# A change to a kernel

A Trainium2 kernel in raw Bass. Each change is traced through the code before it is run; then its result is given, and at the end why.

## The inputs

From the reference program:

~~~python
kernel_name = 'mk_perceiver_d1_seqx_r2_679ff5'
~~~

The reference program's inputs, by name, type and shape:

~~~text
x: float32 [16, 64, 512]
ctx_1024: float32 [16, 1601, 512]
L0_xattn_w_q: float32 [512, 512]
L0_xattn_w_kv: float32 [512, 64]
L0_xattn_w_concat: float32 [512, 512]
L0_attn_W_in: float32 [2112, 512]
L0_attn_dw_weight: float32 [1024, 4]
L0_attn_dw_bias: float32 [1024]
L0_attn_W_bc: float32 [4096, 1024]
L0_attn_W_out: float32 [512, 1024]
L0_attn_skip: float32 [1024]
L0_attn_A_log: float32 [32, 32]
L0_attn_dt_bias: float32 [32]
L0_ffn_prototypes: float32 [32, 512]
L0_ffn_B: float32 [32, 16, 512]
L0_ffn_A: float32 [32, 512, 16]
L0_ffn_bias: float32 [32, 512]
L0_ffn_temp: float32 []
~~~

## The kernel

This version passes the check below. Parts that the changes do not touch are left out, as marked.

~~~python
import numpy as np
import concourse.bass as bass
from concourse import mybir
from contextlib import ExitStack
F32 = mybir.dt.float32
F16 = mybir.dt.float16
U32 = mybir.dt.uint32
ALU = mybir.AluOpType
ACT = mybir.ActivationFunctionType
AX = mybir.AxisListType
P = 128
B, T, D = 16, 64, 512
TOK = B * T
NKEY = 1601
H, DH = 16, 32
DC = D // P
KT = -(-NKEY // P)
BLK = [(0, 401)] + [(401 + 400 * i, 400) for i in range(3)]
DI, SH, SN = 1024, 32, 32
VC = DI // P
NG = 8
HT = TOK // 2
HB = B // 2
PG = 2
NPASS = NG // PG
CS = 2
ST = T // CS
HS = HB * CS
NS = PG * HS
NP, RK = 32, 16
XS, WS = 16.0, 256.0
UNS = 1.0 / (XS * WS)
QB = (2, 3, 6, 7)
MS = 256.0
SC = 1.0 / (XS * XS * DH ** 0.5)
EPS = 1e-5
CH = D * D // P
HCHUNKS = 2 + 2 * NG + 2 + 2
NCHUNK = 4 + HCHUNKS
SEQ = [0, 1] + 2 * list(range(2, 2 + HCHUNKS)) + [2 + HCHUNKS, 3 + HCHUNKS]
FIRST, PIECES = 4, 2 * NCHUNK
ITEMS = 36
V_STEP = 2
DS, AS = 4096.0, 16.0
EARLY = ST // 4
LOG1P = [(-1.0) ** (k + 1) / k for k in range(1, 9)]
def wait(eng, sem, n):
    if isinstance(n, int) and n <= 0:
        return
    eng.wait_ge(sem, n)
def build(nc, x_in, ctx_in, w_in, wkv_in, wp_in, proto_in, protot_in, bias_in, conv_in, dwb_in, skip_in, alog_in,
          dtb_in, temp_in, out):
    es = ExitStack()
    with es:
        def sb(name, shape, dt=F32):
            return es.enter_context(nc.sbuf_tensor(name, shape, dt))
        def sem(name):
            return es.enter_context(nc.semaphore(name))
        x = sb("x", [P, 8, D])
        ident = sb("ident", [P, P])
        ones = sb("ones", [P, P])
        head_ones = sb("head_ones", [P, P])
        causal = sb("causal", [P, T])
        wkv = sb("wkv", [P, DC, 2 * DH])
        wp = sb("wp", [P, DC, 64])
        wph, wpl = sb("wph", [P, DC, 64], F16), sb("wpl", [P, DC, 64], F16)
# ... lines 67 to 82 left out
        io = sb("io", [P, NP])
        rstd = sb("rstd", [P, 8])
        wst = sb("wst", [P, 2, CH // 2])
        wh, wl = sb("wh", [P, 2, CH], F16), sb("wl", [P, 2, CH], F16)
        words = 39900
        arena = sb("arena", [P, words])
        cursor = [0]
        def carve(n, dt=F32):
            a = cursor[0]
            cursor[0] += n
            assert cursor[0] <= words, cursor
            v = arena[:, a:a + n]
            return v if dt == F32 else v.bitcast(dt)
        ctx = [carve(DC * NKEY).rearrange("p (c k) -> p c k", c=DC) for _ in range(2)]
        qs = carve(B * H * T // 2, F16)
        ks = [carve(802, F16) for _ in range(2)]
        vt = carve(1602)
        vv = [carve(KT * DH).rearrange("p (k n) -> p k n", k=KT) for _ in range(2)]
        pr = [carve(2 * 512) for _ in range(2)]
        oth = carve(DC * TOK // 2, F16).rearrange("p (c t) -> p c t", c=DC)
        otl = carve(DC * TOK // 2, F16).rearrange("p (c t) -> p c t", c=DC)
        rl = carve(DC * T).rearrange("p (c t) -> p c t", c=DC)
        on = [carve(DC * T).rearrange("p (c t) -> p c t", c=DC) for _ in range(2)]
        mxp = carve(8 * 4).rearrange("p (i k) -> p i k", i=8)
        mx = carve(8)
        eye8 = carve(8 * P)[0:8, :].rearrange("p (i n) -> p i n", i=8)
        xn_a = carve(2 * D).rearrange("p (u d) -> p u d", u=2)
        cursor[0] = DC * NKEY
        xah = carve(DC * TOK // 2, F16).rearrange("p (c t) -> p c t", c=DC)
        xal = carve(DC * TOK // 2, F16).rearrange("p (c t) -> p c t", c=DC)
        cursor[0] = 0
        xbh = carve(DC * HT // 2, F16).rearrange("p (c t) -> p c t", c=DC)
        xbl = carve(DC * HT // 2, F16).rearrange("p (c t) -> p c t", c=DC)
        val = carve(VC * HT).rearrange("p (v t) -> p v t", v=VC)
        vh = carve(VC * HT // 2, F16).rearrange("p (v t) -> p v t", v=VC)
        vl = carve(VC * HT // 2, F16).rearrange("p (v t) -> p v t", v=VC)
        ut0 = cursor[0]
# ... lines 120 to 168 left out
        hl = carve(2 * DC * P // 2, F16).rearrange("p (u c t) -> p u c t", u=2, c=DC)
        ps = es.enter_context(nc.psum_tensor("ps", [P, 8, 512], F32))
        w16 = nc.dram_tensor("w16", (NCHUNK, 2, P, CH), F16, kind="Internal").ap()
        s_x = [sem("x_first_half_loaded"), sem("x_second_half_loaded")]
        s_wkv, s_small, s_proto = sem("wkv_loaded"), sem("small_loaded"), sem("proto_loaded")
        s_late = sem("proto_rows_loaded")
        s_ctx = [sem("ctx0_loaded"), sem("ctx1_loaded")]
        s_wld = [sem("weight_piece0_loaded"), sem("weight_piece1_loaded")]
        s_wout = [sem("split_piece0_stored"), sem("split_piece1_stored")]
        s_w16 = [sem("split_chunk0_loaded"), sem("split_chunk1_loaded")]
        s_whi, s_wsc, s_wlo = sem("weight_hi"), sem("weight_scaled"), sem("weight_lo")
        s_pool, s_dve, s_act = sem("pool_step"), sem("dve_step"), sem("act_step")
        s_const, s_cdve, s_cact = sem("pool_constants"), sem("dve_constants"), sem("act_constants")
        ln_sems = [[sem(f"ln{k}_{n}") for n in ("var", "std", "xn", "tr", "hi", "lo")] for k in range(6)]
        s_q, s_qhi, s_qlo = sem("q_products"), sem("q_hi"), sem("q_lo")
        s_item, s_itemfree, s_khi = sem("item_ready"), sem("item_used"), sem("k_hi")
        s_mx, s_s2, s_exp, s_pv = sem("maxima"), sem("scores"), sem("probs"), sem("probs_used")
        s_pvfree = sem("sums_read")
        s_rl = sem("reciprocals")
        s_oh, s_ol, s_y, s_x1 = sem("attn_hi"), sem("attn_lo"), sem("concat_products"), sem("x1")
        s_vp, s_cv, s_silu = sem("value_products"), sem("conv_done"), sem("value_f32")
        s_vhi, s_vlo = sem("value_hi"), sem("value_lo")
        s_ut, s_utc = sem("value_transposed"), sem("ut_ready")
        s_pp, s_pe1, s_pdr = sem("param_products"), sem("param_exp"), sem("dt_k_ready")
        s_bc, s_bcc = sem("coef_broadcast"), sem("coef_ready")
        s_rec = sem("recurrence_step")
        s_bp, s_raw = sem("bc_products"), sem("bc_copied")
        s_sq, s_ss, s_lg, s_rn = sem("bc_squared"), sem("sum_of_squares"), sem("norm_log"), sem("norm_ready")
        s_cm, s_pdz = sem("conv_last_tap"), sem("params_zeroed")
        s_normed, s_drive = sem("bc_normed"), sem("b_with_dt")
        s_det, s_dinv = sem("determinant"), sem("inverse_determinant")
        s_bt, s_k, s_kk, s_yp, s_yv = sem("b_ready"), sem("kernel_products"), sem("kernel_masked"), sem("y_products"), sem("y_ready")
        s_ct = sem("c_ready")
        s_kh, s_ye = sem("kernels_of_two_heads"), sem("y_of_even_batches")
        s_gp, s_gs, s_gy, s_ghi, s_glo = sem("gate_products"), sem("gate_silu"), sem("gated"), sem("gated_hi"), sem("gated_lo")
        s_oq, s_op, s_xo = sem("out_first_half"), sem("out_products"), sem("x2")
        s_xx, s_pb = sem("x_squares"), sem("p2_broadcast")
        s_xp, s_d2, s_sqd, s_dif, s_e, s_wn = sem("proto_products"), sem("dist2"), sem("dist"), sem("dist_shift"), sem("weights_exp"), sem("router_ready")
        s_iota = sem("iota")
        s_wtt, s_wt = sem("router_transposed"), sem("router_t")
        s_hp, s_hw, s_ht, s_hhi, s_hlo = sem("h_products"), sem("h_weighted"), sem("h_transposed"), sem("h_hi"), sem("h_lo")
        s_fp, s_fo, s_out = sem("ffn_products"), sem("x3"), sem("out_stored")
        LN = [(xn_a, (0, 1)), (xn_a, (4, 5)), (xn_b, (6, 7)), (xn_b, (6, 7)), (xn_c, (4, 5)), (xn_c, (0, 1))]
        block = es.enter_context(nc.Block())
        def chunk_at(half, n):
            return 2 + half * HCHUNKS + n
        def chunk_used(s):
            if s < 2:
                return (s_q, s_y)[s], 8
            half, n = divmod(s - 2, HCHUNKS)
            if half == 2:
                return (s_hp, s_fp)[n], 8
            if n < 2:
                return s_vp, 8 * half + 4 * (n + 1)
            if n < 2 + 2 * NG:
                return s_bp, 4 * NG * half + 2 * (n - 1)
            if n < 4 + 2 * NG:
                return s_gp, 8 * half + 4 * (n - 1 - 2 * NG)
            return (s_oq, s_op)[n - 4 - 2 * NG], 4 * (half + 1)
        def weights_there(pe, s):
            if s < 2:
                pe.wait_ge(s_wlo, 2 * (s + 1))
            else:
                pe.wait_ge(s_w16[s % 2], 32 * (s // 2))
        def split3(pairs):
            (ah, al), (bh, bl) = pairs
            return [(ah, bh), (ah, bl), (al, bh)]
        @block.sync
        def _(sp):
            for t in range(8):
                sp.dma_start(x[:, t, :], x_in[t]).then_inc(s_x[t // 4], 16)
            def weight_piece(q):
                wait(sp, s_wlo, q - 1)
                sp.dma_start(wst[:, q % 2, :], w_in[q // 2, :, (q % 2) * (CH // 2):(q % 2 + 1) * (CH // 2)]
                             ).then_inc(s_wld[q % 2], 16)
            def split_out(q):
                c, r = divmod(q, 2)
                cols = slice(r * (CH // 2), (r + 1) * (CH // 2))
                sp.wait_ge(s_wlo, q + 1)
                sp.dma_start(w16[c, 0, :, cols], wh[:, 0, cols]).then_inc(s_wout[r], 16)
                sp.dma_start(w16[c, 1, :, cols], wl[:, 0, cols]).then_inc(s_wout[r], 16)
# ... lines 250 to 263 left out
            def split_some(n):
                for q in range(*n):
                    split_out(q)
                    if q + 2 < PIECES:
                        weight_piece(q + 2)
# ... lines 269 to 289 left out
        def _(pool):
            n = [0]
            def link(ins):
                n[0] += 1
                ins.then_inc(s_pool, 1)
                pool.wait_ge(s_pool, n[0])
            nc.gpsimd.iota(io[:, :], pattern=[[1, NP]], base=0, channel_multiplier=0,
                           allow_small_or_imprecise_dtypes=True).then_inc(s_iota, 1)
            pool.wait_ge(s_iota, 1)
            link(nc.gpsimd.memset(ident[:, :], 0.0))
# ... lines 300 to 312 left out
            for q in range(PIECES):
# ... lines 314 to 320 left out
                elif q >= FIRST:
                    pool.wait_ge(s_wout[r], 32 * (c - 2))
                nc.gpsimd.tensor_scalar(wh[:, d, lo], st, WS, 0.0, ALU.mult, ALU.add).then_inc(s_whi, 1)
                pool.wait_ge(s_whi, q + 1)
                nc.gpsimd.tensor_scalar(st, st, WS, 0.0, ALU.mult, ALU.add).then_inc(s_wsc, 1)
                pool.wait_ge(s_wsc, q + 1)
                nc.gpsimd.tensor_tensor(wl[:, d, lo], st, wh[:, d, lo], ALU.subtract).then_inc(s_wlo, 1)
# ... lines 328 to 332 left out
        def _(pe):
            mm = nc.tensor.matmul
            def bank(b):
                return ps[:, b, :]
            def layer_norm(k):
                var, stdd, xnr, tr, hi, lo = ln_sems[k]
                xn, banks = LN[k]
                for i in range(4):
                    pe.wait_ge(xnr, i + 1)
                    wait(pe, hi, i - 1)
                    wait(pe, lo, i - 1)
                    for c in range(DC):
                        last = nc.tensor.transpose(bank(banks[i % 2])[:, c * P:(c + 1) * P],
                                                   xn[:, i % 2, c * P:(c + 1) * P], ident[:, :])
                    last.then_inc(tr, 1)
            pe.wait_ge(s_const, 4)
            layer_norm(0)
            W = wh[:, 0, :].rearrange("p (c n) -> p c n", c=DC), wl[:, 0, :].rearrange("p (c n) -> p c n", c=DC)
            weights_there(pe, 0)
            for u in range(8):
# ... lines 353 to 359 left out
                for a, b in ((W[0], xah), (W[0], xal), (W[1], xah)):
                    for c in range(DC):
                        last = mm(bank(QB[m])[:, :], a[:, c, m * P:(m + 1) * P], b[:, c, n2 * HT:(n2 + 1) * HT],
                                  start=(k == 0), stop=(k == 3 * DC - 1))
                        k += 1
                last.then_inc(s_q, 1)
            def item_bank(b, p):
                wait(pe, s_itemfree, ITEMS * b + p - 2)
                return bank(5 + p % 3)
            def kv(b, u, p, first):
                if p == 0:
                    pe.wait_ge(s_ctx[u], first)
                o = item_bank(b, p)
                for c in range(DC):
                    for r in range(2):
                        k0, n = BLK[2 * p + r]
                        last = mm(o[64 * r:64 * r + 64, 0:n], wkv[:, c, :], ctx[u][:, c, k0:k0 + n],
                                  start=(c == 0), stop=(c == DC - 1))
                last.then_inc(s_item, 1)
            def v_there(b):
                item_bank(b, 2)
                wait(pe, s_khi, 4 * (b + 1))
            def v_turn(b):
                o = bank(7)
                for kt in range(KT):
                    nk = min(P, NKEY - kt * P)
                    last = nc.tensor.transpose(o[0:nk, 32 * kt:32 * kt + 32], vt[96:128, kt * P:kt * P + nk],
                                               ident[96:128, 96:128])
                last.then_inc(s_item, 1)
            def s1(b, u, i, part):
                for blk in (2 * part, 2 * part + 1):
                    k0, n = BLK[blk]
                    o = item_bank(b, 3 + 4 * i + blk)
                    if i == 0 and blk == 0:
                        wait(pe, s_itemfree, ITEMS * b + 2)
                    mm(o[:, 0:n], qs[0:96, bass.ds(b * 1024 + i * P, P)], ks[u][0:96, k0:k0 + n],
                       start=True, stop=True).then_inc(s_item, 1)
            def turn_max(b):
                o = item_bank(b, 35)
                wait(pe, s_mx, b + 1)
                nc.tensor.transpose(o[0:8, 0:P], mx, ident[:, :]).then_inc(s_item, 1)
            def prepare(b, u, kt, first, product):
                if kt < 2:
                    kv(b, u, kt, first)
                if V_STEP < kt <= V_STEP + 8:
                    s1(b, u, kt - V_STEP - 1, 0)
                product()
                if V_STEP < kt <= V_STEP + 8:
                    s1(b, u, kt - V_STEP - 1, 1)
                if kt == V_STEP + 9:
                    turn_max(b)
            def s2(b, u, kt):
                k = KT * b + kt
                s = (KT * u + kt) % 2
                nk = min(P, NKEY - kt * P)
                wait(pe, s_exp, k - 1)
                if kt == 0:
                    wait(pe, s_itemfree, ITEMS * (b + 1))
                for q in range(2):
                    last = mm(ps[0:nk, 2 * s + q, :], ks[u][0:104, kt * P:kt * P + nk],
                              qs[0:104, bass.ds(b * 1024 + q * 512, 512)], start=True, stop=True)
                last.then_inc(s_s2, 1)
            def pv(b, u, kt):
                k = KT * b + kt
                s = (KT * u + kt) % 2
                nk = min(P, NKEY - kt * P)
                wait(pe, s_exp, k + 1)
                if kt == 0:
                    wait(pe, s_pvfree, b)
                for k, a in enumerate((vv[u][0:nk, kt, :], ones[0:nk, 0:DH])):
                    for j in range(4):
                        last = mm(ps[32 * j:32 * j + 32, 4, 256 * k:256 * k + 256].rearrange("p (c t) -> p c t", c=DC), a,
                                  pr[s][0:nk, :].rearrange("p (c j t) -> p c j t", c=DC, j=4)[:, :, j, :],
                                  start=(kt == 0 and k == 0), stop=(kt == KT - 1 and k == 1))
                last.then_inc(s_pv, 1)
            def batch(b, u, nxt):
                s2(b, u, 0)
                for kt in range(KT):
                    turn = nxt is not None and kt == V_STEP + 1
                    if turn:
                        v_there(b + 1)
                    if kt + 1 < KT:
                        s2(b, u, kt + 1)
                    if turn:
                        v_turn(b + 1)
                    if nxt is not None:
                        prepare(b + 1, 1 - u, kt, nxt, lambda: pv(b, u, kt))
                    else:
                        pv(b, u, kt)
            pe.wait_ge(s_wkv, 16)
            wait(pe, s_qlo, 8)
            for kt in range(KT):
                if kt == V_STEP + 1:
                    v_there(0)
                    v_turn(0)
                prepare(0, 0, kt, 16, lambda: None)
            batch(0, 0, 16)
            batch(1, 1, 32)
# ... lines 458 to 464 left out
            for t in range(8):
# ... lines 466 to 469 left out
                for a, b in ((oth, Wc[0]), (oth, Wc[1]), (otl, Wc[0])):
                    for c in range(DC):
                        last = mm(bank(t % 2), a[:, c, t * P:(t + 1) * P], b[:, c, :],
                                  start=(k == 0), stop=(k == 3 * DC - 1))
                        k += 1
                last.then_inc(s_y, 1)
            def wide(half, n, v, dst, done):
# ... lines 477 to 483 left out
                for a, b in ((hi, xbh), (hi, xbl), (lo, xbh)):
                    for c in range(DC):
                        last = mm(dst, a[:, c, cols], b[:, c, :], start=(k == 0), stop=(k == 3 * DC - 1))
                        k += 1
                last.then_inc(done, 1)
            def params(hf):
                layer_norm(2 + hf)
                pe.wait_ge(ln_sems[2 + hf][4], 4)
                pe.wait_ge(ln_sems[2 + hf][5], 4)
                pe.wait_ge(s_cact, 2)
                pe.wait_ge(s_cdve, 4)
                k = 0
                for a, b in ((wph, xbh), (wph, xbl), (wpl, xbh)):
                    for c in range(DC):
                        last = mm(ps[0:64, 4, :], a[:, c, :], b[:, c, :], start=(k == 0), stop=(k == 3 * DC - 1))
                        k += 1
                last.then_inc(s_pp, 1)
            def spread(hf, p, m, o):
                wait(pe, s_bcc, 3 * PG * (NPASS * hf + p) + m - 1)
                g, j = divmod(m, 3)
                c0 = (PG * p + g) * P
                mm(o, (sel_a, sel_1, sel_1)[j][0:96, c0:c0 + P], pd[0:96, j % 2, :], start=True, stop=True).then_inc(s_bc, 1)
            def first_spread(hf):
                wait(pe, s_pdr, hf + 1)
                for m in range(3 * PG):
                    spread(hf, 0, m, bank(6 + m % 2))
            pe.wait_ge(s_x1, 8)
            params(0)
            for hf in range(2):
# ... lines 513 to 521 left out
                for n in range(8):
                    vq, bp = divmod(n, 4)
                    pe.wait_ge(s_silu, 8 * hf + 4 * vq + 4)
                    wait(pe, s_utc, 8 * hf + n - 1)
                    for c in range(4):
                        last = nc.tensor.transpose(bank(6 + n % 2)[:, c * P:(c + 1) * P],
                                                   val[:, 4 * vq + c, bp * P:(bp + 1) * P], ident[:, :])
                    last.then_inc(s_ut, 1)
                pe.wait_ge(s_vhi, 8 * (hf + 1))
                pe.wait_ge(s_vlo, 8 * (hf + 1))
                def bc(g, j):
                    G = NG * hf + g
# ... lines 534 to 547 left out
                def ss(g, j):
                    n = 4 * (NG * hf + g) + j
                    pe.wait_ge(s_sq, n + 1)
                    wait(pe, s_lg, n)
                    mm(bank(4), head_ones[:, :], sq[j % 2], start=True, stop=True).then_inc(s_ss, 1)
                def kernels(g):
                    G = NG * hf + g
# ... lines 555 to 573 left out
                def outputs(g):
                    G = NG * hf + g
# ... lines 576 to 593 left out
                    def spread_two(k):
                        if g % PG == 0 and p < NPASS:
                            for m in (2 * k, 2 * k + 1):
                                spread(hf, p, m, bank(6 + m % 2))
# ... lines 598 to 656 left out
            pe.wait_ge(s_pb, 1)
            mm(ps[:, 6, 0:NP], ones[0:NP, :], p2d[0:NP, :], start=True, stop=True).then_inc(s_pb, 1)
            for k in (4, 5):
                pe.wait_ge(ln_sems[k][4], 4)
                pe.wait_ge(ln_sems[k][5], 4)
            for t in range(8):
                k = 0
                for a, b in ((xch, pth), (xch, ptl), (xcl, pth)):
                    for c in range(DC):
                        last = mm(ps[:, 7, t * NP:(t + 1) * NP], a[:, c, t * P:(t + 1) * P], b[:, c, :],
                                  start=(k == 0), stop=(k == 3 * DC - 1))
                        k += 1
# ... lines 669 to 672 left out
            def h_tile(t):
                wait(pe, s_hw, t - 1)
                k = 0
                for a, b in ((xch, Wb[0]), (xch, Wb[1]), (xcl, Wb[0])):
                    for c in range(DC):
                        last = mm(bank(t % 2), a[:, c, t * P:(t + 1) * P], b[:, c, :], start=(k == 0), stop=(k == 3 * DC - 1))
                        k += 1
                last.then_inc(s_hp, 1)
# ... lines 681 to 692 left out
            for t in range(8):
# ... lines 694 to 702 left out
                o = bank(2 + t % 2)
                mm(o, wt[0:NP, t, :], ebias, start=True, stop=False)
                pe.wait_ge(s_hhi, t + 1)
                pe.wait_ge(s_hlo, t + 1)
                k = 0
                for a, b in ((hh, Wa[0]), (hh, Wa[1]), (hl, Wa[0])):
                    for c in range(DC):
                        last = mm(o, a[:, t % 2, c, :], b[:, c, :], start=False, stop=(k == 3 * DC - 1))
                        k += 1
                last.then_inc(s_fp, 1)
        @block.scalar
        def _(act):
            n = [0]
            f = nc.scalar.activation
            def link(ins):
                n[0] += 1
                ins.then_inc(s_act, 1)
                act.wait_ge(s_act, n[0])
# ... lines 721 to 737 left out
            act.wait_ge(s_proto, 2 * 16)
            f(amat[:, :], alog[:, :], ACT.Exp).then_inc(s_cact, 1)
            f(wph[:, :, :], wp[:, :, :], ACT.Copy, scale=WS).then_inc(s_cact, 1)
            f(pth[:, :, :], proto_t[:, :, :], ACT.Copy, scale=WS).then_inc(s_cact, 1)
            for u in range(8):
                n2, m = divmod(u, 4)
                act.wait_ge(s_q, u + 1)
                for j in range(4):
                    dst = qs[0:32, :].rearrange("p (b h t) -> p b h t", b=B, h=H)[:, n2 * HB:(n2 + 1) * HB, 4 * m + j, :]
                    last = f(dst, ps[32 * j:32 * j + 32, QB[m], :].rearrange("p (b t) -> p b t", b=HB), ACT.Copy,
                             scale=1.0 / WS)
                last.then_inc(s_qhi, 1)
            def kv(b, u, p):
                if p == 0:
                    wait(act, s_pv, KT * (b - 1))
                act.wait_ge(s_item, ITEMS * b + p + 1)
                for r in range(2):
                    k0, w = BLK[2 * p + r]
                    f(ks[u][0:32, k0:k0 + w], ps[64 * r:64 * r + 32, 5 + p, 0:w], ACT.Copy, scale=XS)
                    f(vt[96:128, k0:k0 + w], ps[64 * r + 32:64 * r + 64, 5 + p, 0:w], ACT.Copy).then_inc(s_khi, 1)
            def probs(b, u, kt):
                k = KT * b + kt
                s = (KT * u + kt) % 2
                nk = min(P, NKEY - kt * P)
                wait(act, s_pv, k - 1)
                act.wait_ge(s_s2, k + 1)
                f(pr[s][0:nk, :].rearrange("p (q n) -> p q n", q=2), ps[0:nk, 2 * s:2 * s + 2, :], ACT.Exp,
                  scale=SC).then_inc(s_exp, 1)
            def attn_hi(b, u):
                wait(act, s_pvfree, b + 1)
                f(oth[:, :, bass.ds(b * T, T)], on[u], ACT.Copy, scale=XS).then_inc(s_oh, 1)
            def batch(b, u, first=False, more=True):
                for kt in range(KT):
                    probs(b, u, kt)
                    if kt == 0 and not first:
                        attn_hi(b - 1, 1 - u)
                    if more and kt < 2:
                        kv(b + 1, 1 - u, kt)
            act.wait_ge(s_cdve, 1)
            for p in range(2):
                kv(0, 0, p)
            batch(0, 0, first=True)
            batch(1, 1)
            with act.Fori(1, B // 2 - 1) as i:
                batch(2 * i, 0)
                batch(2 * i + 1, 1)
            batch(B - 2, 0)
            batch(B - 1, 1, more=False)
            attn_hi(B - 1, 1)
            def params(hf):
                wait(act, s_gp, 8 * hf)
                layer_norm(2 + hf, xbh)
                nc.scalar.preload_act_table_set("natural_log_exp_and_others")
                act.wait_ge(s_pp, hf + 1)
                f(cp[0:32, 0, :], ps[0:32, 4, :], ACT.Exp, bias=dtb[:, 0:1], scale=UNS).then_inc(s_pe1, 1)
                k = cp[0:32, 3, :]
                link(f(k, ps[32:64, 4, :], ACT.Exp, scale=-UNS))
                link(f(k, k, ACT.Ln, bias=1.0))
                f(k, k, ACT.Exp, scale=-1.0).then_inc(s_pe1, 1)
            def spread(hf, p, m):
                g, j = divmod(m, 3)
                act.wait_ge(s_bc, 3 * PG * (NPASS * hf + p) + m + 1)
                dst = coef[p % 2][:, j, g, :] if j < 2 else ndt[p % 2][:, g, :]
                f(dst, ps[:, 6 + m % 2, :], ACT.Copy, scale=(1.0 / (DS * AS), 1.0 / DS, -1.0 / DS)[j],
                  bias=(0.0, 1.0, 0.0)[j]).then_inc(s_bcc, 1)
            params(0)
            for hf in range(2):
                def last_tap(v):
                    act.wait_ge(s_vp, 8 * hf + v + 1)
                    f(raw[:, v % 2, :], ps[:, 4 + v % 2, :], ACT.Copy, scale=conv_w[:, v, 3:4]).then_inc(s_cm, 1)
# ... lines 808 to 819 left out
                for m in range(8):
                    vq, bp = divmod(m, 4)
                    act.wait_ge(s_ut, 8 * hf + m + 1)
                    f(ut[:, bp, 512 * vq:512 * vq + 512], ps[:, 6 + m % 2, :], ACT.Copy).then_inc(s_utc, 1)
                nc.scalar.preload_act_table_set("natural_log_exp_and_others")
                for g in range(NG):
                    G = NG * hf + g
                    p = g // PG + 1
                    def spread_two(k):
                        if g % PG == 0 and p < NPASS:
                            for m in (2 * k, 2 * k + 1):
                                spread(hf, p, m)
                    def norm(j):
                        N = 4 * G + j
                        r = rn[:, j, :]
                        act.wait_ge(s_ss, N + 1)
                        wait(act, s_normed, G)
                        if j >= 2:
                            wait(act, s_ct, G)
                        f(r, ps[:, 4, :], ACT.Ln, bias=tiny[:, 0:1]).then_inc(s_lg, 1)
                        act.wait_ge(s_lg, N + 1)
                        link(f(r, r, ACT.Exp, scale=0.5))
                        link(f(r, r, ACT.Ln, bias=tiny[:, 1:2]))
                        f(r, r, ACT.Exp, scale=-1.0).then_inc(s_rn, 1)
                    for j in range(4):
                        N = 4 * G + j
# ... lines 846 to 848 left out
                        if j < 2:
                            wait(act, s_drive, G)
                        else:
                            wait(act, s_bt, G)
                            wait(act, s_ct, G)
# ... lines 854 to 863 left out
                    link(f(d[:, 1, :], d[:, 1, :], ACT.Ln))
                    link(f(d[:, 1, :], d[:, 1, :], ACT.Exp, scale=-1.0))
                    f(d[:, 0, :], d[:, 1, :], ACT.Copy, scale=-1.0).then_inc(s_dinv, 1)
                for v in range(VC):
# ... lines 868 to 871 left out
                for v in range(VC):
                    if v == 4 and hf == 0:
                        params(1)
                    act.wait_ge(s_gy, 8 * hf + v + 1)
# ... lines 876 to 886 left out
            act.wait_ge(s_dif, 1)
            f(ew, ds, ACT.Exp, scale=nit[:, 3:4]).then_inc(s_e, 1)
            for q in range(2):
                act.wait_ge(s_wtt, q + 1)
# ... lines 891 to 898 left out
        def _(dve):
            n = [0]
            V = nc.vector
            def link(ins):
                n[0] += 1
                ins.then_inc(s_dve, 1)
                dve.wait_ge(s_dve, n[0])
            def moments(k, ready):
                tiles = range(4 * (k % 2), 4 * (k % 2) + 4)
                for i in tiles:
                    ready(i)
                    link(V.bn_stats(stats[:, i, :], x[:, i, :]))
                    link(V.bn_aggr(mv[:, i, :], stats[:, i, :]))
                V.tensor_scalar(rstd[:, tiles[0]:tiles[0] + 4], mv[:, tiles[0]:tiles[0] + 4, 1], EPS, None,
                                ALU.add).then_inc(ln_sems[k][0], 1)
            def normalise(k, hi_t, lo_t, t0=0):
                var, stdd, xnr, tr, hi, lo = ln_sems[k]
# ... lines 916 to 919 left out
                def normed(i):
                    wait(dve, tr, i - 1)
                    if k >= 4:
                        wait(dve, s_xx, t0 + i - 1)
                    V.tensor_scalar(xn[:, i % 2, :], x[:, x0 + i, :], mv[:, x0 + i, 0:1], rstd[:, x0 + i:x0 + i + 1],
                                    ALU.subtract, ALU.mult).then_inc(xnr, 1)
# ... lines 926 to 938 left out
            for h in range(4):
                link(V.memset(head_ones[32 * h:32 * h + 32, 32 * h:32 * h + 32], 1.0))
            link(V.memset(ones[:, :], 1.0))
            link(V.memset(sel_1[:, :], 0.0))
            for k in range(2):
                moments(k, lambda i: dve.wait_ge(s_x[k], 4 * 16))
                normalise(k, xah, xal, 4 * k)
            for u in range(2):
                last = V.memset(ks[u][96:104, 0:NKEY], MS)
            last.then_inc(s_cdve, 1)
            for u in range(8):
                n2, m = divmod(u, 4)
                dve.wait_ge(s_qhi, u + 1)
                view = [qs[32 * r:32 * r + 32, :].rearrange("p (b h t) -> p b h t", b=B, h=H)[:, n2 * HB:(n2 + 1) * HB]
                        for r in range(3)]
                V.tensor_copy(view[1][:, :, 4 * m:4 * m + 4, :], view[0][:, :, 4 * m:4 * m + 4, :])
                for j in range(4):
                    h = 4 * m + j
                    last = V.scalar_tensor_tensor(view[2][:, :, h, :], ps[32 * j:32 * j + 32, QB[m], :].rearrange(
                        "p (b t) -> p b t", b=HB), 1.0 / WS, view[0][:, :, h, :], ALU.mult, ALU.subtract)
                last.then_inc(s_qlo, 1)
            def attn_lo(b, u):
                dve.wait_ge(s_oh, b + 1)
                cols = bass.ds(b * T, T)
                V.scalar_tensor_tensor(otl[:, :, cols], on[u], XS, oth[:, :, cols], ALU.mult, ALU.subtract).then_inc(s_ol, 1)
            def prepare(b, u, low=False):
                for p, (k0, w) in enumerate(BLK):
                    r = p % 2
                    dve.wait_ge(s_khi, 4 * b + p + 1)
                    last = V.scalar_tensor_tensor(ks[u][32:64, k0:k0 + w], ps[64 * r:64 * r + 32, 5 + p // 2, 0:w], XS,
                                                  ks[u][0:32, k0:k0 + w], ALU.mult, ALU.subtract)
                    last = V.tensor_copy(ks[u][64:96, k0:k0 + w], ks[u][0:32, k0:k0 + w])
                    if r:
                        last.then_inc(s_itemfree, 1)
                if low:
                    attn_lo(b - 2, u)
                dve.wait_ge(s_item, ITEMS * b + 3)
                wait(dve, s_pv, KT * (b - 1))
                vp = ps[:, 7, 0:KT * 32].rearrange("p (k n) -> p k n", k=KT)
                V.tensor_copy(vv[u][:, 0:KT - 1, :], vp[:, 0:KT - 1, :])
                nk = NKEY - (KT - 1) * P
                last = V.tensor_copy(vv[u][0:nk, KT - 1, :], vp[0:nk, KT - 1, :])
                last.then_inc(s_itemfree, 1)
                for i in range(8):
                    for k, (k0, w) in enumerate(BLK):
                        p = 3 + 4 * i + k
                        dve.wait_ge(s_item, ITEMS * b + p + 1)
                        V.tensor_reduce(mxp[:, i, k:k + 1], ps[:, 5 + p % 3, 0:w], AX.X, ALU.max).then_inc(s_itemfree, 1)
                dve.wait_ge(s_itemfree, ITEMS * b + 35)
                V.tensor_reduce(mx, mxp, AX.X, ALU.max, negate=True).then_inc(s_mx, 1)
                dve.wait_ge(s_item, ITEMS * b + 36)
                V.tensor_tensor(qs[96:104, bass.ds(b * 1024, 1024)].rearrange("p (i n) -> p i n", i=8),
                                ps[0:8, 7, 0:P].unsqueeze(1).to_broadcast([8, 8, P]), eye8[:, :, :],
                                ALU.mult).then_inc(s_itemfree, 1)
            def finish(b, u):
                dve.wait_ge(s_pv, KT * (b + 1))
                o = ps[:, 4, :].rearrange("p (k c t) -> p k c t", k=2, c=DC)
                V.reciprocal(rl, o[:, 1]).then_inc(s_rl, 1)
                dve.wait_ge(s_rl, b + 1)
                V.tensor_tensor(on[u], o[:, 0], rl, ALU.mult).then_inc(s_pvfree, 1)
            prepare(0, 0)
            dve.wait_ge(s_const, 4)
            dve.wait_ge(s_cact, 3)
            dve.wait_ge(s_proto, 2 * 16)
            diag = ident[0:32, 0:32].unsqueeze(2).to_broadcast([32, 32, 32])
            hv = "p (h n) -> p h n"
            link(V.tensor_scalar(ah[:, :], amat[:, :], AS, None, ALU.mult))
            link(V.scalar_tensor_tensor(al[:, :], amat[:, :], AS, ah[:, :], ALU.mult, ALU.subtract))
            for row, a in ((0, ah), (32, ah), (64, al)):
                last = V.tensor_tensor(sel_a[row:row + 32, :].rearrange(hv, h=32), a[:, :].unsqueeze(1).to_broadcast([32, 32, 32]),
                                       diag, ALU.mult)
            last.then_inc(s_cdve, 1)
            V.tensor_copy(sel_1[0:32, :].rearrange(hv, h=32), diag)
            V.tensor_copy(sel_1[32:64, :].rearrange(hv, h=32), diag).then_inc(s_cdve, 1)
            V.scalar_tensor_tensor(wpl[:, :, :], wp[:, :, :], WS, wph[:, :, :], ALU.mult, ALU.subtract).then_inc(s_cdve, 1)
            V.scalar_tensor_tensor(ptl[:, :, :], proto_t[:, :, :], WS, pth[:, :, :], ALU.mult, ALU.subtract)
            link(V.tensor_scalar(nit[:, 1:2], nit[:, 0:1], -1.0, None, ALU.mult))
            link(V.tensor_tensor(nit[:, 1:2], nit[:, 0:1], nit[:, 1:2], ALU.max))
            link(V.tensor_scalar(nit[:, 1:2], nit[:, 1:2], 0.1, None, ALU.max))
            link(V.reciprocal(nit[:, 2:3], nit[:, 1:2]))
            link(V.tensor_scalar(nit[:, 3:4], nit[:, 2:3], -1.0, None, ALU.mult))
            prepare(1, 1)
            finish(0, 0)
            prepare(2, 0, low=True)
            finish(1, 1)
            with dve.Fori(1, B // 2 - 1) as i:
                prepare(2 * i + 1, 1, low=True)
                finish(2 * i, 0)
                prepare(2 * i + 2, 0, low=True)
                finish(2 * i + 1, 1)
            prepare(B - 1, 1, low=True)
            finish(B - 2, 0)
            attn_lo(B - 2, 0)
            finish(B - 1, 1)
            attn_lo(B - 1, 1)
            def attn_residual(t):
                dve.wait_ge(s_y, t + 1)
                V.scalar_tensor_tensor(x[:, t, :], ps[:, t % 2, :], UNS, x[:, t, :], ALU.mult, ALU.add).then_inc(s_x1, 1)
                dve.wait_ge(s_x1, t + 1)
            moments(2, attn_residual)
            for t in range(4, 8):
                attn_residual(t)
            def params(hf):
                dve.wait_ge(s_pe1, 2 * hf + 2)
                y, r, kd = (cp[0:32, j, :] for j in (0, 2, 3))
                if hf == 0:
                    dve.wait_ge(s_pdz, 1)
                link(V.tensor_scalar(y, y, 0.11, None, ALU.min))
                link(V.tensor_scalar(r, y, LOG1P[-1], None, ALU.mult))
                for c in LOG1P[-2::-1]:
                    link(V.scalar_tensor_tensor(r, r, c, y, ALU.add, ALU.mult))
                dt, dk = cp[0:32, 1, :], r
                link(V.tensor_scalar(dt, r, 1e-4, 0.1, ALU.max, ALU.min))
# ... lines 1052 to 1057 left out
            def start(hf, p):
                w = psi[p % 2].rearrange("p c (s k) t -> p c s k t", k=CS)
                if p:
                    dve.wait_ge(s_ct, NG * hf + PG * (p - 1))
                last = None
                for c, first, then in ((0, 0.0, 1.0), (1, 1.0, 0.0), (2, -1.0, 0.0), (3, 0.0, 1.0)):
                    V.memset(w[:, c, :, 0, 0], first)
                    last = V.memset(w[:, c, :, 1, 0], then)
                link(last)
                dve.wait_ge(s_bcc, 3 * PG * (NPASS * hf + p + 1))
            def recur(hf, p, t0, t1):
# ... lines 1069 to 1073 left out
                def at(a, t):
                    return a[:, :, :, bass.ds(t, 1)].rearrange("p r s o -> p r (s o)")
                def step(t, r):
                    q, p_, c = at(w[:, 0:2], t), at(w[:, 2:4], t), at(cj, t)
                    n_ = nd4[:, :, bass.ds(t, 1)].rearrange("p s o -> p (s o)")
                    V.tensor_tensor(rm, p_.unsqueeze(1).to_broadcast(sh), c.unsqueeze(2).to_broadcast(sh),
                                    ALU.mult).then_inc(s_rec, 1)
                    V.tensor_tensor(at(w[:, 2:4], t + 1), q, n_.unsqueeze(1).to_broadcast([P, 2, NS]),
                                    ALU.mult).then_inc(s_rec, 1)
                    dve.wait_ge(s_rec, r + 2)
                    V.tensor_tensor(w[:, :, :, bass.ds(t + 1, 1)].rearrange("p (j r) s o -> p j (r s o)", j=2),
                                    rm.rearrange("p j r s -> p j (r s)"), at(sk, t), ALU.add).then_inc(s_rec, 1)
                    dve.wait_ge(s_rec, r + 3)
                UN = 8
# ... lines 1088 to 1091 left out
            for hf in range(2):
                def split_value(v):
                    dve.wait_ge(s_vhi, 8 * hf + v + 1)
                    V.scalar_tensor_tensor(vl[:, v, :], val[:, v, :], XS, vh[:, v, :], ALU.mult, ALU.subtract).then_inc(s_vlo, 1)
                def split_gated(v):
                    dve.wait_ge(s_ghi, 8 * hf + v + 1)
                    V.scalar_tensor_tensor(vl[:, v, :], val[:, v, :], XS, vh[:, v, :], ALU.mult, ALU.subtract).then_inc(s_glo, 1)
                for v in range(VC):
# ... lines 1100 to 1102 left out
                    for k in (2, 1, 0):
                        s = 3 - k
                        ins = V.scalar_tensor_tensor(o[:, :, s:T], src[:, :, 0:T - s], conv_w[:, v, k:k + 1], o[:, :, s:T],
                                                     ALU.mult, ALU.add)
                        if k:
                            link(ins)
                        else:
                            ins.then_inc(s_cv, 1)
                    if v:
                        split_value(v - 1)
                    if v == 1 and hf == 0:
                        params(0)
                split_value(VC - 1)
# ... lines 1116 to 1118 left out
                def join(g):
                    gi = g % PG
                    w = psi[g // PG % 2][:, :, gi * HS:(gi + 1) * HS].rearrange("p c (s k) t -> p c s k t", k=CS)
                    sh = [P, 2, HB, ST]
                    a, b = (t2[:, k, :].rearrange("p (r s t) -> p r s t", r=2, t=ST) for k in range(2))
                    for c in range(2):
                        V.tensor_tensor(a, w[:, 2 * c, :, 1, 1:].unsqueeze(1).to_broadcast(sh),
                                        w[:, 0:2, :, 0, ST:].to_broadcast(sh), ALU.mult)
                        link(V.tensor_tensor(b, w[:, 2 * c + 1, :, 1, 1:].unsqueeze(1).to_broadcast(sh),
                                             w[:, 2:4, :, 0, ST:].to_broadcast(sh), ALU.mult))
                        link(V.tensor_tensor(w[:, 2 * c:2 * c + 2, :, 1, 1:], a, b, ALU.add))
                    link(V.tensor_copy(w[:, :, :, 1, 0], w[:, :, :, 0, ST]))
                def masked(g):
                    G = NG * hf + g
                    dve.wait_ge(s_k, G + 1)
                    wait(dve, s_yp, G)
                    V.tensor_tensor(kk.rearrange("p (n t) -> p n t", t=T),
                                    ps[:, 6:8, :].rearrange("p a (n t) -> p (a n) t", t=T),
                                    causal[:, :].unsqueeze(1).to_broadcast([P, 16, T]), ALU.mult).then_inc(s_kk, 1)
                def outputs(g):
                    G = NG * hf + g
                    dve.wait_ge(s_yp, G + 1)
                    V.scalar_tensor_tensor(val[:, g, :], val[:, g, :], skip[:, g:g + 1], ps[:, 5, :], ALU.mult,
                                           ALU.add).then_inc(s_yv, 1)
                def determinant(g):
                    gi = g % PG
                    w, d = (a[g // PG % 2] for a in (psi, dd))
                    sl = slice(gi * HS, (gi + 1) * HS)
                    q_, p_ = w[:, 0:2, sl, 1:ST + 1], w[:, 2:4, sl, 1:ST + 1]
                    d1 = d[:, 1, :].rearrange("p (b t) -> p b t", b=HS)
                    d0 = d[:, 0, :].rearrange("p (b t) -> p b t", b=HS)
                    wait(dve, s_dinv, NG * hf + g)
                    wait(dve, s_ct, NG * hf + g)
                    V.tensor_tensor(d0, p_[:, 0], q_[:, 1], ALU.mult)
                    link(V.tensor_tensor(d1, p_[:, 1], q_[:, 0], ALU.mult))
                    V.tensor_tensor(d1, d1, d0, ALU.subtract).then_inc(s_det, 1)
                def vectors(g):
                    G = NG * hf + g
# ... lines 1157 to 1163 left out
                    def rows(a):
                        return a.rearrange("p (b t) -> p b t", b=HS).unsqueeze(1).to_broadcast(full)
                    def v4(a):
                        return a.rearrange(bt4, b=HS)
# ... lines 1168 to 1176 left out
                    link(V.tensor_tensor(v4(t2), q0, rows(t1[:, 1, :]), ALU.mult))
                    V.tensor_tensor(bt, bt, t2, ALU.add).then_inc(s_bt, 1)
                    dve.wait_ge(s_bt, G + 1)
                    q1, p1 = q_, p_
# ... lines 1181 to 1219 left out
                def residual(t):
                    dve.wait_ge(s_op, t + 1)
                    V.scalar_tensor_tensor(x[:, t, :], ps[:, t % 4, :], UNS, x[:, t, :], ALU.mult, ALU.add).then_inc(s_xo, 1)
                if hf == 0:
                    for t in range(4):
                        residual(t)
                else:
                    def residual_there(t):
                        residual(t)
                        dve.wait_ge(s_xo, t + 1)
# ... lines 1230 to 1268 left out
            def weighted(t):
                dve.wait_ge(s_hp, t + 1)
                wait(dve, s_ht, t - 1)
                V.scalar_tensor_tensor(hw[:, t % 2, :].rearrange("p (n r) -> p n r", n=NP),
                                       ps[:, t % 2, :].rearrange("p (n r) -> p n r", n=NP), UNS,
                                       wn[:, t, :].unsqueeze(2).to_broadcast([P, NP, RK]), ALU.mult,
                                       ALU.mult).then_inc(s_hw, 1)
            weighted(0)
            for t in range(8):
# ... lines 1278 to 1283 left out
                dve.wait_ge(s_fp, t + 1)
                V.scalar_tensor_tensor(x[:, t, :], ps[:, 2 + t % 2, :], UNS, x[:, t, :], ALU.mult, ALU.add).then_inc(s_fo, 1)
def kernel(x, ctx_1024, L0_xattn_w_q, L0_xattn_w_kv, L0_xattn_w_concat, L0_attn_W_in, L0_attn_dw_weight, L0_attn_dw_bias,
           L0_attn_W_bc, L0_attn_W_out, L0_attn_skip, L0_attn_A_log, L0_attn_dt_bias, L0_ffn_prototypes, L0_ffn_B,
# ... lines 1288 to 1291 left out
    def lay(v, split, order, shape):
        return np.ascontiguousarray(a(v).reshape(split).transpose(order).reshape(shape))
# ... lines 1294 to 1321 left out
    args = [nc.dram_tensor("in_" + k, v.shape, mybir.dt.from_np(v.dtype), kind="ExternalInput").ap() for k, v in arrays.items()]
    out = nc.dram_tensor("out_x", (8, P, D), F32, kind="ExternalOutput").ap()
# ... lines 1324 to 1327 left out
~~~

## The check

Each version is built for the chip and then run in the instruction-level simulator with its race detector on. The run must end, and the outputs must be finite and agree with the reference within bounds. A version can fail by a data race, a semaphore race, a deadlock, NaN or inf, wrong values, a read of memory that it has not written, or a refusal by the build. The simulator fills memory that was never written with NaN and refuses most reads of bytes that still belong to an earlier tile.

## Change 1, to the kernel above

~~~diff
--- before.py
+++ after.py
@@ -40,6 +40,7 @@
 SEQ = [0, 1] + 2 * list(range(2, 2 + HCHUNKS)) + [2 + HCHUNKS, 3 + HCHUNKS]
 FIRST, PIECES = 4, 2 * NCHUNK
 ITEMS = 36
+PAIRS = 6
 V_STEP = 2
 DS, AS = 4096.0, 16.0
 EARLY = ST // 4
@@ -98,7 +99,7 @@
         ks = [carve(802, F16) for _ in range(2)]
         vt = carve(1602)
         vv = [carve(KT * DH).rearrange("p (k n) -> p k n", k=KT) for _ in range(2)]
-        pr = [carve(2 * 512) for _ in range(2)]
+        pr = [carve(2 * 512) for _ in range(4)]
         oth = carve(DC * TOK // 2, F16).rearrange("p (c t) -> p c t", c=DC)
         otl = carve(DC * TOK // 2, F16).rearrange("p (c t) -> p c t", c=DC)
         rl = carve(DC * T).rearrange("p (c t) -> p c t", c=DC)
@@ -184,6 +185,7 @@
         s_item, s_itemfree, s_khi = sem("item_ready"), sem("item_used"), sem("k_hi")
         s_mx, s_s2, s_exp, s_pv = sem("maxima"), sem("scores"), sem("probs"), sem("probs_used")
         s_pvfree = sem("sums_read")
+        s_sum, s_ones = sem("pair_summed"), sem("pair_sums_used")
         s_rl = sem("reciprocals")
         s_oh, s_ol, s_y, s_x1 = sem("attn_hi"), sem("attn_lo"), sem("concat_products"), sem("x1")
         s_vp, s_cv, s_silu = sem("value_products"), sem("conv_done"), sem("value_f32")
@@ -209,6 +211,8 @@
         s_hp, s_hw, s_ht, s_hhi, s_hlo = sem("h_products"), sem("h_weighted"), sem("h_transposed"), sem("h_hi"), sem("h_lo")
         s_fp, s_fo, s_out = sem("ffn_products"), sem("x3"), sem("out_stored")
         LN = [(xn_a, (0, 1)), (xn_a, (4, 5)), (xn_b, (6, 7)), (xn_b, (6, 7)), (xn_c, (4, 5)), (xn_c, (0, 1))]
+        def pr_slot(u, kt):
+            return (kt + 2 * u) % 4
         block = es.enter_context(nc.Block())
         def chunk_at(half, n):
             return 2 + half * HCHUNKS + n
@@ -421,17 +425,30 @@
                 last.then_inc(s_s2, 1)
             def pv(b, u, kt):
                 k = KT * b + kt
-                s = (KT * u + kt) % 2
+                s = pr_slot(u, kt)
                 nk = min(P, NKEY - kt * P)
                 wait(pe, s_exp, k + 1)
                 if kt == 0:
                     wait(pe, s_pvfree, b)
-                for k, a in enumerate((vv[u][0:nk, kt, :], ones[0:nk, 0:DH])):
-                    for j in range(4):
-                        last = mm(ps[32 * j:32 * j + 32, 4, 256 * k:256 * k + 256].rearrange("p (c t) -> p c t", c=DC), a,
-                                  pr[s][0:nk, :].rearrange("p (c j t) -> p c j t", c=DC, j=4)[:, :, j, :],
-                                  start=(kt == 0 and k == 0), stop=(kt == KT - 1 and k == 1))
-                last.then_inc(s_pv, 1)
+                for j in range(4):
+                    last = mm(ps[32 * j:32 * j + 32, 4, 0:256].rearrange("p (c t) -> p c t", c=DC), vv[u][0:nk, kt, :],
+                              pr[s][0:nk, :].rearrange("p (c j t) -> p c j t", c=DC, j=4)[:, :, j, :],
+                              start=(kt == 0), stop=False)
+                if kt < KT - 1:
+                    last.then_inc(s_pv, 1)
+                if kt >= 2 and kt % 2 == 0:
+                    pair_sums(b, u, kt // 2 - 1)
+                if kt == KT - 1:
+                    column_sums(s, nk, True).then_inc(s_pv, 1)
+            def column_sums(s, nk, stop):
+                for j in range(4):
+                    last = mm(ps[32 * j:32 * j + 32, 4, 256:512].rearrange("p (c t) -> p c t", c=DC), ones[0:nk, 0:DH],
+                              pr[s][0:nk, :].rearrange("p (c j t) -> p c j t", c=DC, j=4)[:, :, j, :],
+                              start=False, stop=stop)
+                return last
+            def pair_sums(b, u, m):
+                wait(pe, s_sum, PAIRS * b + m + 1)
+                column_sums(pr_slot(u, 2 * m), P, False).then_inc(s_ones, 1)
             def batch(b, u, nxt):
                 s2(b, u, 0)
                 for kt in range(KT):
@@ -759,9 +776,15 @@
                 k = KT * b + kt
                 s = (KT * u + kt) % 2
                 nk = min(P, NKEY - kt * P)
-                wait(act, s_pv, k - 1)
+                bp, kp = (b, kt - 4) if kt >= 4 else (b - 1, (10, 11, 12, 9)[kt])
+                if kp % 2 == 0 and kp < KT - 1:
+                    wait(act, s_ones, PAIRS * bp + kp // 2 + 1)
+                else:
+                    wait(act, s_pv, KT * bp + kp + 1)
+                    if kp < KT - 1:
+                        wait(act, s_sum, PAIRS * bp + kp // 2 + 1)
                 act.wait_ge(s_s2, k + 1)
-                f(pr[s][0:nk, :].rearrange("p (q n) -> p q n", q=2), ps[0:nk, 2 * s:2 * s + 2, :], ACT.Exp,
+                f(pr[pr_slot(u, kt)][0:nk, :].rearrange("p (q n) -> p q n", q=2), ps[0:nk, 2 * s:2 * s + 2, :], ACT.Exp,
                   scale=SC).then_inc(s_exp, 1)
             def attn_hi(b, u):
                 wait(act, s_pvfree, b + 1)
@@ -961,7 +984,12 @@
                 dve.wait_ge(s_oh, b + 1)
                 cols = bass.ds(b * T, T)
                 V.scalar_tensor_tensor(otl[:, :, cols], on[u], XS, oth[:, :, cols], ALU.mult, ALU.subtract).then_inc(s_ol, 1)
-            def prepare(b, u, low=False):
+            def pair_sum(b, u, m):
+                wait(dve, s_exp, KT * b + 2 * m + 2)
+                wait(dve, s_pv, KT * b + 2 * m + 1)
+                even, odd = pr[pr_slot(u, 2 * m)], pr[pr_slot(u, 2 * m + 1)]
+                V.tensor_tensor(even, even, odd, ALU.add).then_inc(s_sum, 1)
+            def prepare(b, u, low=False, sums=True):
                 for p, (k0, w) in enumerate(BLK):
                     r = p % 2
                     dve.wait_ge(s_khi, 4 * b + p + 1)
@@ -972,6 +1000,8 @@
                         last.then_inc(s_itemfree, 1)
                 if low:
                     attn_lo(b - 2, u)
+                if sums:
+                    pair_sum(b - 1, 1 - u, 0)
                 dve.wait_ge(s_item, ITEMS * b + 3)
                 wait(dve, s_pv, KT * (b - 1))
                 vp = ps[:, 7, 0:KT * 32].rearrange("p (k n) -> p k n", k=KT)
@@ -984,6 +1014,10 @@
                         p = 3 + 4 * i + k
                         dve.wait_ge(s_item, ITEMS * b + p + 1)
                         V.tensor_reduce(mxp[:, i, k:k + 1], ps[:, 5 + p % 3, 0:w], AX.X, ALU.max).then_inc(s_itemfree, 1)
+                    if sums and i % 2 == 0:
+                        pair_sum(b - 1, 1 - u, i // 2 + 1)
+                if sums:
+                    pair_sum(b - 1, 1 - u, PAIRS - 1)
                 dve.wait_ge(s_itemfree, ITEMS * b + 35)
                 V.tensor_reduce(mx, mxp, AX.X, ALU.max, negate=True).then_inc(s_mx, 1)
                 dve.wait_ge(s_item, ITEMS * b + 36)
@@ -996,7 +1030,7 @@
                 V.reciprocal(rl, o[:, 1]).then_inc(s_rl, 1)
                 dve.wait_ge(s_rl, b + 1)
                 V.tensor_tensor(on[u], o[:, 0], rl, ALU.mult).then_inc(s_pvfree, 1)
-            prepare(0, 0)
+            prepare(0, 0, sums=False)
             dve.wait_ge(s_const, 4)
             dve.wait_ge(s_cact, 3)
             dve.wait_ge(s_proto, 2 * 16)
@@ -1029,6 +1063,8 @@
             prepare(B - 1, 1, low=True)
             finish(B - 2, 0)
             attn_lo(B - 2, 0)
+            for m in range(PAIRS):
+                pair_sum(B - 1, 1, m)
             finish(B - 1, 1)
             attn_lo(B - 1, 1)
             def attn_residual(t):
~~~

### Trace

1. The hunks in order.
- `PAIRS = 6`: a new constant.
- `pr` grows from two to four slots of 1024 words, so every later `carve` in the first arena layout moves up 2048 words.
- Two semaphores are added, `s_sum` and `s_ones`.
- `pr_slot(u, kt) = (kt + 2u) % 4` is added.
- TensorE `pv`: V products stay per `kt` in bank 4 columns 0:256. Ones products in columns 256:512 run once per pair plus once for `kt` 12.
- ScalarE `probs`: `wait(act, s_pv, k - 1)` is replaced by waits on `s_ones`, `s_pv` and `s_sum`.
- VectorE: `pair_sum` adds odd into even in place. Calls go into `prepare` with flag `sums`, and six more precede `finish(B - 1, 1)`.

2. Space. KT = ceil(1601/128) = 13. Cursor in words: ctx 12808, qs 21000, ks 22604, vt 24206, vv 25038, pr 29134, oth and otl 33230, rl 33486, on 33998, mxp and mx 34038, eye8 35062, xn_a 36086. The assert limit is 39900. `arena` itself does not grow. `xah` and `xal` start at 6404 and end at 10500, inside `ctx[1]`, clear of all moved buffers. The printed names give about 137 semaphores against the 256 on the core that the Trainium skill (its overview) gives, of which some are reserved.

3. Could the moved `oth`, `otl`, `on` or `xn_a` collide with the second layout? Its printed part ends at `ut0` = 10240 words. The remaining carves and the Pool lines that zero the parameters are left out. VectorE runs eight `attn_residual` steps, with `dve.wait_ge(s_y, t + 1)`, before `params(0)`; those follow every read of `oth`. The left-out writers cannot be judged, so a small doubt stays.

4. Slots. Even batch (u=0): kt 0..12 use slots 0,1,2,3,...,0. Its last users are slot 0: kt 12, slot 1: kt 9, slot 2: kt 10, slot 3: kt 11. Odd batch: kt 0,1,2,3 use 2,3,0,1, so the previous users are 10, 11, 12, 9. From odd to even: kt 12 holds 14%4=2, kt 9 holds 3, 10 holds 0, 11 holds 1, and the new kt 0..3 take 0,1,2,3. That is again 10, 11, 12, 9, matching `(10, 11, 12, 9)[kt]`. For kt >= 4 the user is kt-4.

5. Is every reader of a slot finished before the exp overwrites it? An even `kp` below 12 is read by V products, read and written by `pair_sum`, then read by `column_sums`. `s_ones` at 6bp + kp/2 + 1 comes from the last of these. The earlier V products complete first, since the Trainium skill (TensorE page) states matmuls complete in program order. An odd `kp` is read by V products (`s_pv`, 13bp+kp+1) and by `pair_sum` (`s_sum`), and both are waited. `kp` 12 is read by V and ones products; its single `s_pv` increment sits on the ones product, value 13bp+13. All closed.

6. First batch: bp=-1. Kt 0 asks `s_ones` -6+5+1=0; kt 1 asks `s_pv` -1 and `s_sum` 0; kt 2 asks 0; kt 3 asks -3 and -1. All are skipped by `n <= 0`, rightly, as no user exists. Inside `Fori` the first b is 2, so bp=1 and the counts are positive.

7. `pair_sum` hazards. `s_exp` 13b+2m+2 covers both exps. `s_pv` 13b+2m+1 covers the V product that reads `even` before it is overwritten. The V product of 2m+1 only reads `odd`, as does the add. TensorE reads the sum after `wait(pe, s_sum, PAIRS * b + m + 1)`. Input and output are the same fp32 SBUF bytes element for element, with both inputs starting at partition 0. Pair 5 is kt 10 and 11, keys up to 1536, so all 128 rows are written; kt 12 uses nk=65 rows in both its products.

8. Bank 4 bits. At kt 0 each of the four quadrants gets one `start=True` V product, which the Trainium skill (PSUM page) says clears the whole bank on that quadrant. Columns 256:512 then have clear bits. The first pair product comes at kt 2 with `start=False` and overwrites; later ones add. No second start lies in a batch. `stop` falls on the final ones product, after all V products. The sums cover pairs 0..5 plus kt 12: each key once.

9. Can `finish` read early, or the next batch write early? `finish` waits `s_pv` 13(b+1), now on the last ones product. The next `pv` at kt 0 waits `s_pvfree` b, and pair products come later on the same queue. `s_pv` still rises 13 per batch: twelve from V, one from the last ones product.

10. Deadlock, early part of batch b'. VectorE in `prepare(b'+1)` handles K splits from TensorE kt 0 and 1, then pair 0, needing exp 1 and V 0. TensorE asks for pair 0 in `pv` 2, before `v_there` at kt 3. VectorE reaches pair 0 before its wait for the V turn, so neither blocks. Attention-low of b'-1 needs attention-high of b'-1, which ScalarE does after exp 0 of b'; `finish(b'-1)` was already issued.

11. Middle. TensorE kt 3 emits all items for i=0 (3..6). VectorE reduces them, then does pair 1, needing exp 3 and V 2. `pv` 4 wants pair 1; before it `s1` emits items 7 and 8, needing `s_itemfree` offsets 5 and 6, which i=0 gives. Pair 2 follows i=2 (emitted at kt 5) and needs exp 5 and V 4; it is wanted in `pv` 6. Pair 3 follows i=4 (kt 7), wanted at kt 8. Pair 4 follows i=6 (kt 9), wanted at kt 10. The items ahead of each such `pv` need at most the previous i.

12. The exps. Exp 4 needs `s_ones` 1 from `pv` 2; exp 6 needs it from `pv` 4; exp 12 from `pv` 10. `s2(kt+1)` needs only exp kt-1, and `pv(kt)` needs exp kt, whose release came from `pv(kt-2)`. Odd exps need pair (kt-4)//2: exp 11 asks pair 3. No cycle.

13. End of batch. Pair 5 needs exp 11 and V 10; `s2(11)` ran at kt 10. `turn_max` at kt 11 waits `s_mx`, which follows pair 5 on VectorE. V 10 and exp 11 do not depend on `turn_max`. `pv` 12 then finds pair 5 done. Batch 15 has no `prepare`; VectorE runs `finish(14)`, low of 14, then pairs 0..5. `pv` 0 of batch 15 needs only `finish(14)`.

14. What else relied on the removed `s_pv` k-1 wait? The score banks are protected by `s2` waiting `s_exp` k-1. `ks` and `vt` writes have `wait(act, s_pv, KT * (b - 1))`; for b=1 that is zero, but exp 0 waited `s_s2` 1, issued after `v_turn(0)`. The `on` buffers rest on `s_oh` and `s_pvfree`. Nothing is lost.

15. Each new semaphore has one incrementing engine and a rising count. `pair_sums` and `column_sums` are defined before `pv` is called.

16. Weighing. No printed line yields a fault. The riskiest access is the exp overwriting an even slot that three uses share, closed by `wait(act, s_ones, PAIRS * bp + kp // 2 + 1)`. The remaining doubt is the unseen second layout. The forecast is a pass.

Verdict before the run: it passes the check (chance of passing: 88 in 100).

### Result

The version passed the check. It also gave the right result on a Trainium2 chip.

## Why change 1 passed

A near version deadlocked:

~~~text
DeadlockException: Deadlock detected!
simulate(): machine quiescent with 23 timeline(s) still parked — deadlock:
  Core 0: PE waits for DVE, DVE waits for PE.
  The program has branches, so an instruction said to be still to come may never run.
  Core 0: PE is stuck at I-1259 (Matmult, kernel.py:445): pair_summed (Sem170) is 0 and must be >= 1. DVE I-10214 (TensorTensor, kernel.py:991) would add 1, but comes 3 instructions after I-10210, where DVE is stuck; 35 more instructions would add to it.
[cut]
~~~

From that version to this one:

~~~diff
--- before.py
+++ after.py
@@ -1001,4 +1001,6 @@
                 if low:
                     attn_lo(b - 2, u)
+                if sums:
+                    pair_sum(b - 1, 1 - u, 0)
                 dve.wait_ge(s_item, ITEMS * b + 3)
                 wait(dve, s_pv, KT * (b - 1))
@@ -1008,6 +1010,4 @@
                 last = V.tensor_copy(vv[u][0:nk, KT - 1, :], vp[0:nk, KT - 1, :])
                 last.then_inc(s_itemfree, 1)
-                if sums:
-                    pair_sum(b - 1, 1 - u, 0)
                 for i in range(8):
                     for k, (k0, w) in enumerate(BLK):
~~~

The tightest place is the order in VectorE's `prepare(b + 1)` while batch b runs. At `kt` 2, TensorE's `pv` calls `pair_sums(b, u, 0)` and stops on `s_sum` at 6b + 1. Only in the next trip, `kt` 3, does it issue `v_turn(b + 1)`, which raises `s_item` to 36(b+1) + 3.

In the passing version, `pair_sum(b - 1, 1 - u, 0)` stands before `dve.wait_ge(s_item, ITEMS * b + 3)`. It needs only `s_exp` 2 and `s_pv` 1 of the running batch, both available before TensorE's wait.

The near version had that call after the wait and the two copies into `vv`. With b = 0, TensorE waited for `pair_summed` to be at least 1. VectorE was parked three instructions before I-10214, the add that would raise it. The message does not name VectorE's semaphore; likely it is `s_item` at 39, which `v_turn(1)` raises behind TensorE's own wait.

The deciding rule comes from the code and the message: each engine passes its waits in its own program order, so a signal placed behind a wait cannot release a peer that issues what the wait depends on only after its own wait for that signal. Later pairs hold because the score items ahead of `pair_sum` i // 2 + 1 are issued before the `pv` that wants it.

The trace in hindsight. The forecast was right. Step 10 decided it: pair 0 is wanted in `pv` 2, before the V turn at `kt` 3, and VectorE reaches it before its wait for that turn. Steps 11 and 13 carry this through pairs 1 to 5.

Step 12 is false in "`pv(kt)` needs exp `kt`, whose release came from `pv(kt-2)`". That holds for even `kt` from 4. Exp 5 has `kp` = 1 and waits `s_pv` 13b + 2, from `pv` 1, and `s_sum` 6b + 1. The conclusion of no cycle stands.

Step 3 left the second arena layout open because its lines are left out; the passing run settles it for the simulator, and the chip's result was also right.

To carry over. When a reduction moves to another engine and its consumer waits for it, compare both program orders: the producing call must not stand behind a wait whose signal the consumer issues only after its own wait. Check the first pair of a batch as well as the steady ones.
